# A change to a kernel

A Trainium2 kernel in raw Bass. Each change is traced through the code before it is run; then its result is given, and at the end why.

## The inputs

From the reference program:

~~~python
kernel_name = 'mk_flamingo_gated_d1_seqx_r8_4a3276'
~~~

The reference program's inputs, by name, type and shape:

~~~text
x: float32 [8, 128, 256]
ctx_2048: float32 [8, 128, 256]
g_xattn: float32 [1]
g_ffn: float32 [1]
L0_xattn_wq: float32 [256, 256]
L0_xattn_bq: float32 [256]
L0_xattn_wkv: float32 [512, 256]
L0_xattn_bkv: float32 [512]
L0_xattn_wp: float32 [256, 256]
L0_xattn_bp: float32 [256]
L0_ffn_gate_weight: float32 [64, 256]
L0_ffn_Wg: float32 [64, 176, 256]
L0_ffn_Wu: float32 [64, 176, 256]
L0_ffn_Wd: float32 [64, 256, 176]
L0_ffn_Sg: float32 [352, 256]
L0_ffn_Su: float32 [352, 256]
L0_ffn_Sd: float32 [256, 352]
~~~

## The kernel

This version passes the check below. Parts that the changes do not touch are left out, as marked.

~~~python
import concourse.bass as bass
from concourse import mybir
from contextlib import ExitStack
import numpy as np
P = 128
TILES, TOK, D = 8, 128, 256
T = TILES * TOK
HALF = T // 2
KC = D // P
HEADS, DH = 16, 16
VW = 32
ROWG = 4
HPC = HEADS // KC
EXPERTS, GROUPS, TOPG, TOPK = 64, 8, 3, 6
GSIZE = EXPERTS // GROUPS
CAP = 96
M = 176
MR = M - P
WG = 2 * M
ODD_AT = 64
MAINW = KC * WG + D
MS = 352
# ... lines 23 to 37 stand in the diff
UNIT_BANK = (0, 1, 2, 3, 0, 1, 5, 4)
XQ_BANK = (6, 7, 6, 7)
ST_BANK = 2
Y_BANK = (7,) * (TILES - 2) + (5, 5)
RING = 8
PAIRS = RING // 2
GBUF = 8
OBUF = 8
BEHIND = 4
# ... lines 47 to 49 left out
ROUND = 12582912.0
LOWEST = -87.33
MARK, CHOSEN = 1.0, 2.0
SCALE = 1.0 / float(np.sqrt(DH))
def gated_block(nc, a, out):
# ... lines 55 to 57 left out
    with ctx:
        def sb(name, shape, dt=f32):
            return ctx.enter_context(nc.sbuf_tensor(name, shape, dt))
        def sem(name):
            return ctx.enter_context(nc.semaphore(name))
# ... lines 63 to 65 left out
        parts = dram("parts", (PARTS, D))
        def carver(arena):
            at = [0]
            def cut(n, parts=P):
                at[0] += n
                return arena[0:parts, at[0] - n:at[0]]
            return cut
        stream = sb("stream", [P, 20 * T])
        cut = carver(stream)
        cut(20 * T - 10 * T)
        kEO = cut(KC * TILES * 2 * TOK).rearrange("p (c b j t) -> p c b j t", c=KC, b=TILES, j=2)
        qT = cut(KC * T).rearrange("p (c t) -> p c t", c=KC)
        probs = [cut(HEADS * TOK) for _ in range(2)]
        cut = carver(stream)
        wmain, wrem = [], []
        for _ in range(2):
            wmain += [cut(MAINW) for _ in range(RING)]
            wrem += [cut(D, ODD_AT + MR) for _ in range(PAIRS)]
# ... lines 84 to 91 stand in the diff
        xqT = cut(KC * T).rearrange("p (k t) -> p k t", k=KC)
        w_rows, w_fix = [cut(4 * D).rearrange("p (c h) -> p c h", c=4) for _ in range(2)]
        wkv = cut(KC * 2 * D).rearrange("p (k h) -> p k h", k=KC)
        vpad = cut(TILES * HEADS * VW).rearrange("p (b h e) -> p b h e", b=TILES, h=HEADS)
        headsT = [cut(4 * TOK) for _ in range(2)]
        cut = carver(scratch)
        sact = cut(3 * T)
        sgate = [cut(512) for _ in range(2)]
        key, key2 = [cut(HALF) for _ in range(2)]
        lists = cut(2 * EXPERTS, CAP)
        first, lastm = cut(CAP, CAP), cut(CAP)
        slots = cut(EXPERTS, CAP)
        logit, pexp = [cut(TILES * EXPERTS).rearrange("p (b e) -> p b e", b=TILES) for _ in range(2)]
        eout = cut(TILES * (EXPERTS + 8 - TOPK)).rearrange("p (b e) -> p b e", b=TILES)
        sup = [cut(512) for _ in range(2)]
        gx = [cut(D, CAP) for _ in range(GBUF)]
        rankS = cut(TILES * EXPERTS).rearrange("p (b e) -> p b e", b=TILES)
        third_silu = cut(M, CAP)
        x = sb("x", [P, TILES, D])
        xn = sb("xn", [P, TILES, D])
        xq = sb("xq", [P, TILES, D])
        one_rank = xq[:, 0:2].rearrange("p b h -> p (b h)").rearrange("p (b e) -> p b e", b=TILES)
        ctxT = sb("ctxT", [P, KC, T])
        hT = ctxT
        cut = carver(ctxT[:].rearrange("p k t -> p (k t)"))
# ... lines 117 to 130 left out
        ident = sb("ident", [P, P])
        identb = sb("identb", [P, P], bf16)
        before = sb("before", [P, P])
        beforeb = sb("beforeb", [P, P], bf16)
        lowerb = sb("lowerb", [P, P], bf16)
        onesb = sb("onesb", [P, P], bf16)
        onesf = sb("onesf", [P, P])
        slotc = sb("slotc", [P, 2 + 2 * EXPERTS + 2])
        rowbase, spare = slotc[:, 2:2 + EXPERTS], slotc[:, 2 + EXPERTS:2 + 2 * EXPERTS]
        parity = slotc[:, 2 + 2 * EXPERTS:]
        tokv = xn[:, 0:4].rearrange("p b h -> p (b h)").rearrange("p (i t) -> p i t", i=2)
        zeros = sb("zeros", [P, 2 * D])
# ... lines 143 to 157 left out
        wdiag = sb("wdiag", [P, 2, P])
        wscale = sb("wscale", [P, D])
        oq = sb("oq", [P, TILES, D], bf16)
        oT = [sb(f"oT{i}", [P, KC, P], bf16) for i in range(2)]
        rows = sb("rows", [P, TILES, D])
        cut = carver(rows[:].rearrange("p b h -> p (b h)"))
        gxT = [cut(KC * CAP).rearrange("p (k t) -> p k t", k=KC) for _ in range(2)]
# ... lines 165 to 171 stand in the diff
        rtotal = sb("rtotal", [P, TILES])
        gbest = sb("gbest", [P, TILES, GROUPS + 8 - TOPG])
        gtop = sb("gtop", [P, TILES, 8])
        g8 = sb("g8", [P, TILES, 8])
        e8 = sb("e8", [P, TILES, 8])
        gout = sb("gout", [P, TILES, GROUPS + 8 - TOPG])
        gcap = sb("gcap", [P, TILES, GROUPS])
        cand = sb("cand", [P, TILES, EXPERTS + 8 - TOPK])
        etop = sb("etop", [P, TILES, 8])
        sel = sb("sel", [P, TILES, EXPERTS], bf16)
        selS = sb("selS", [P, HALF], bf16)
        last = sb("last", [P, 4])
        order = sb("order", [2 * EXPERTS, CAP])
        reverse = sb("reverse", [CAP, CAP])
        empty = sb("empty", [CAP, EXPERTS])
        gidx = sb("gidx", [CAP, EXPERTS], u32)
        sidx = sb("sidx", [CAP, EXPERTS], u32)
        sgu = sb("sgu", [P, KC, 2, MS])
        sdn = sb("sdn", [P, 3, D])
        wrank = sb("wrank", [P, TOPK, TILES])
        psum = ctx.enter_context(nc.psum_tensor("psum", [P, 8, 512], f32))
        bank = [psum[:, i] for i in range(8)]
        got_x, got_x2, got_w, got_w2, got_ctx, got_ctx2, got_kv, got_v, got_bias, got_small, got_const, got_gate, got_tokv, got_shared, got_reverse = [
            sem(n) for n in ("got_x", "got_x2", "got_w", "got_w2", "got_ctx", "got_ctx2", "got_kv", "got_v", "got_bias", "got_small", "got_const", "got_gate",
                             "got_tokv", "got_shared", "got_reverse")]
        got_main = [sem(f"got_main{r}") for r in range(2 * RING)]
        got_rows = [sem(f"got_rows{i}") for i in range(GBUF)]
        table_out = sem("table_out")
# ... lines 200 to 206 stand in the diff
        consts_b = sem("consts_b")
        mv_done, bn_done, bn2_done, veps_done, rstd_done, nmr_done, xn_done = [
            sem(n) for n in ("mv_done", "bn_done", "bn2_done", "veps_done", "rstd_done", "nmr_done", "xn_done")]
        xq_done, xqT_psum, xqT_done = sem("xq_done"), sem("xqT_psum"), sem("xqT_done")
        wq_scale, wq_done, w_done, w_psum, wT_done = [sem(n) for n in ("wq_scale", "wq_done", "w_done", "w_psum", "wT_done")]
        unit_psum, unit_done, odd_done, kbias_done = [sem(n) for n in ("unit_psum", "unit_done", "odd_done", "kbias_done")]
        v_psum, v_done = sem("v_psum"), sem("v_done")
        vpad_zero, headsT_done, heads_psum = sem("vpad_zero"), sem("headsT_done"), sem("heads_psum")
        s_psum, max_done, split_done, nm_psum, nm_done, st_psum, exp_done, pv_psum, norm_done, oq_done, att_chain, ors_done, round_done = [
            sem(n) for n in ("s_psum", "max_done", "split_done", "nm_psum", "nm_done", "st_psum", "exp_done",
                             "pv_psum", "norm_done", "oq_done", "att_chain", "ors_done", "round_done")]
        oT_psum, oT_done, y_psum, y1_done, x2_done = [
            sem(n) for n in ("oT_psum", "oT_done", "y_psum", "y1_done", "x2_done")]
        h_done, hT_psum, hT_done, logit_psum, shift_done, pexp_done = [
            sem(n) for n in ("h_done", "hT_psum", "hT_done", "logit_psum", "shift_done", "pexp_done")]
        weight_done, sel_done, selT_psum, key_done, pos_psum, over_done, overT_psum, overT_done = [
            sem(n) for n in ("weight_done", "sel_done", "selT_psum", "key_done", "pos_psum", "over_done",
                             "overT_psum", "overT_done")]
        selS_done, rank_psum, rankS_done, key_made, last_done = [
            sem(n) for n in ("selS_done", "rank_psum", "rankS_done", "key_made", "last_done")]
        slotc_done, lists_done, lists_psum = sem("slotc_done"), sem("lists_done"), sem("lists_psum")
        order_done, slot_psum, idx_done = sem("order_done"), sem("slot_psum"), sem("idx_done")
# ... lines 229 to 238 stand in the diff
        def rem_slot(j):
            return j % (2 * PAIRS)
        units = [("k", 0, 0), ("k", 1, 0), ("k", 0, 1), ("k", 1, 1), ("q", 0, 0), ("q", 1, 0), ("q", 0, 1), ("q", 1, 1)]
        token_rows = lambda t, n: t.rearrange("(a p) h -> p a h", p=P)[:, n]
        block = ctx.enter_context(nc.Block())
        @block.sync
        def _(sp):
            sp.dma_start(x[:, 0:4], a["x"][:, 0:4]).then_inc(got_x, 16)
            sp.dma_start(wkv[:, :, 0:D], a["wkv"][:, :, 0:D]).then_inc(got_kv, 16)
            sp.dma_start(ctxT[:, :, 0:512], a["ctxT"][:, :, 0:512]).then_inc(got_ctx, 16)
            sp.dma_start(x[:, 4:8], a["x"][:, 4:8]).then_inc(got_x2, 16)
            sp.dma_start(w_rows[:, 0:2], a["w_rows"][:, 0:2]).then_inc(got_w, 16)
            sp.dma_start(ctxT[:, :, 512:T], a["ctxT"][:, :, 512:T]).then_inc(got_ctx2, 16)
            sp.dma_start(wkv[:, :, D:2 * D], a["wkv"][:, :, D:2 * D]).then_inc(got_v, 16)
            sp.dma_start(w_rows[:, 2:4], a["w_rows"][:, 2:4]).then_inc(got_w2, 16)
            sp.dma_start(gateT[:], a["gateT"]).then_inc(got_gate, 16)
            sp.dma_start(reverse[:], a["reverse"]).then_inc(got_reverse, 16)
            sp.wait_ge(pool_set, 1)
            sp.dma_start(table[T:ROWS].rearrange("(p a) h -> p (a h)", p=P), zeros[:]).then_inc(table_out, 16)
            sp.dma_start(sgu[:], a["sgu"]).then_inc(got_shared, 16)
            sp.dma_start(sdn[:, 0:2], a["sdn"][0:2 * P].rearrange("(c p) h -> p c h", p=P)).then_inc(got_shared, 16)
            sp.dma_start(sdn[0:SCH[2][1], 2], a["sdn"][2 * P:MS]).then_inc(got_shared, 16)
            def load(e, r):
                sp.dma_start(wmain[r], a["wmain"][e]).then_inc(got_main[r], 16)
            def load_rem(j, r):
                sp.dma_start(wrem[r], a["wrem"][j]).then_inc(got_main[2 * r + 1], 16)
# ... lines 265 to 268 left out
            sp.dma_start(parts[0:TOPK * T].rearrange("(p a b) h -> p a (b h)", p=P, b=2),
                         zeros[:, 0:2 * D].unsqueeze(1).broadcast_to([P, TOPK * T // P // 2, 2 * D])).then_inc(parts_zero, 16)
            sp.wait_ge(oq_done, TILES)
            sp.dma_start(tokv, a["tokv"]).then_inc(got_tokv, 16)
            sp.wait_ge(pv_psum, TILES)
# ... lines 274 to 277 left out
            for b in range(0, TILES, 2):
                sp.wait_ge(h_done, b + 2)
                for n in (b, b + 1):
                    sp.dma_start(table[P * n:P * n + P], rows[:, n]).then_inc(table_out, 16)
            with sp.Fori(0, LAPS) as lap:
                for r in range(2 * RING):
                    if r % 2 == 0:
                        sp.wait_ge(down_psum, lap * (2 * PAIRS) + (r // 2 + 1))
                        sp.nop(nofuse=True)
                    e = bass.ds(lap * (2 * RING) + (2 * RING + r), 1)
                    load_from = a["wmain"][e].squeeze(0)
                    sp.dma_start(wmain[r], load_from).then_inc(got_main[r], 16)
# ... lines 290 to 302 stand in the diff
        def _(pool):
            g = nc.gpsimd
            g.memset(zeros[:], 0.0).then_inc(pool_set, 1)
            g.memset(vpad, 0.0).then_inc(vpad_zero, 1)
            pool.wait_ge(vpad_zero, 1)
            g.memset(vpad[:, :, :, DH:DH + 1], 1.0).then_inc(vpad_zero, 1)
            g.memset(neghalf[:], -0.5).then_inc(pool_set, 1)
            g.memset(onesb[:], 1.0).then_inc(pool_set, 1)
# ... lines 311 to 318 left out
            for i in range(2):
                n = slice(4 * i, 4 * i + 4)
# ... lines 321 to 323 left out
            for i in range(2):
                g.tensor_scalar(w_fix[:, i], w_rows[:, i], wrs[:, i:i + 1], ROUND, ALU.mult, ALU.add).then_inc(wq_done, 1)
            for i in range(2):
                pool.wait_ge(wq_done, 1 + i)
                g.tensor_scalar(w_rows[:, i], w_fix[:, i], ROUND, wsc[:, i:i + 1], ALU.subtract, ALU.mult).then_inc(wq_done, 1)
            pool.wait_ge(got_const, 32)
            g.tensor_copy(identb[:], ident[:]).then_inc(consts_b, 1)
            g.tensor_copy(beforeb[:], before[:]).then_inc(consts_b, 1)
# ... lines 332 to 335 left out
            for b in range(TILES):
                pool.wait_ge(xn_done, b + 1)
                g.tensor_tensor(x[:, b], x[:, b], bvp[:, 1], ALU.add).then_inc(xp_done, 1)
            def residual(m):
                pool.wait_ge(y1_done, m + 1)
                g.tensor_tensor(x[:, m], xq[:, m], x[:, m], ALU.add).then_inc(x2_done, 1)
            def heads_to_int(b):
                pool.wait_ge(ors_done, b + 1)
                g.tensor_scalar(xn[:, b], xq[:, b], ors[:, b:b + 1], ROUND, ALU.mult, ALU.add).then_inc(round_done, 1)
                pool.wait_ge(round_done, b + 1)
                g.tensor_scalar(oq[:, b], xn[:, b], ROUND, None, ALU.subtract).then_inc(oq_done, 1)
# ... lines 347 to 362 left out
            def shared_hidden(u):
                h, c = u // 3, u % 3
                n = SCH[c][1]
                pool.wait_ge(sgate_done, u + 1)
                pool.wait_ge(sup_done, u + 1)
                g.tensor_tensor(sact[0:n, c * T + 512 * h:c * T + 512 * h + 512], sgate[u % 2][0:n], sup[u % 2][0:n], ALU.mult).then_inc(sact_done, 1)
# ... lines 369 to 371 left out
            g.tensor_tensor(key2, selS[:], tokv[:, 1], ALU.mult).then_inc(key_done, 1)
            g.tensor_tensor(first, ident[0:CAP, 0:CAP], slotc[0:CAP, 0:1].broadcast_to([CAP, CAP]), ALU.mult).then_inc(slotc_done, 1)
# ... lines 374 to 377 left out
            def gather(e):
                g.indirect_dma_start(gx[e % GBUF], None, table, bass.IndirectOffsetOnAxis(gidx[:, e:e + 1], 0)).then_inc(got_rows[e % GBUF], 16)
            def scatter(e):
                pool.wait_ge(orow_done, e + 1)
                g.indirect_dma_start(parts, bass.IndirectOffsetOnAxis(sidx[:, e:e + 1], 0), orow[e % OBUF], None).then_inc(out_done[e % OBUF], 16)
            pool.wait_ge(table_out, 16 * (TILES + 1))
            pool.wait_ge(idx_done, 1)
# ... lines 385 to 405 stand in the diff
            act.dma_start(bqk[:], a["bqk"]).then_inc(got_bias, 16)
            act.dma_start(slotc[:], a["consts"][:, 2 * P:]).then_inc(got_bias, 16)
            for i, t in enumerate((ident, before)):
                act.dma_start(t[:], a["consts"][:, P * i:P * i + P]).then_inc(got_const, 16)
            act.dma_start(gates[:], a["gates"].broadcast_to([P, 2])).then_inc(got_small, 16)
            for i in range(2):
                act.dma_start(bvp[:, i], a["bvp"][i:i + 1].broadcast_to([P, D])).then_inc(got_small, 16)
            def unit_out(u):
# ... lines 414 to 417 left out
                else:
                    for j in range(2):
                        s.activation(kEO[:, c, 4 * half:4 * half + 4, j], bank[UNIT_BANK[u]].rearrange("p (b t) -> p b t", b=4), ACT.Identity,
                                     bias=kbias[:, c, j:j + 1], scale=parity[:, j:j + 1]).then_inc((unit_done, odd_done)[j], 1)
            def normalise(b):
                s.activation(xn[:, b], x[:, b], ACT.Identity, bias=nmr[:, b:b + 1], scale=rstd[:, b:b + 1]).then_inc(xn_done, 1)
            def xq_across(j):
                act.wait_ge(xqT_psum, j + 1)
                s.activation(xqT[:, :, 256 * j:256 * j + 256], bank[XQ_BANK[j]][:].rearrange("p (k t) -> p k t", k=KC), ACT.Copy).then_inc(xqT_done, 1)
# ... lines 427 to 437 left out
            s.activation(wqT[:].rearrange("p k (c o) -> p c k o", c=2), bank[4].rearrange("p (c k o) -> p c k o", c=2, k=KC), ACT.Copy).then_inc(wT_done, 1)
# ... lines 439 to 451 left out
            s.activation(wpT[:].rearrange("p k (c o) -> p c k o", c=2), bank[5][:, 0:256].bitcast(bf16).rearrange("p (c k o) -> p c k o", c=2, k=KC), ACT.Copy).then_inc(wT_done, 1)
            def negmax_across(b):
# ... lines 454 to 456 left out
                s.activation(negmaxT[b % 2][:], bank[7][:, 256:256 + TOK // 2].bitcast(bf16), ACT.Copy).then_inc(nm_done, 1)
            def heads_out(b):
# ... lines 459 to 461 left out
                s.activation(headsT[b % 2], bank[6], ACT.Copy).then_inc(headsT_done, 1)
            def heads_row(m):
                act.wait_ge(oT_psum, m + 1)
                s.activation(oT[m % 2][:], bank[6][:, 0:TOK].bitcast(bf16).rearrange("p (k t) -> p k t", k=KC), ACT.Copy).then_inc(oT_done, 1)
            def second_norm(b):
                s.activation(rows[:, b, 0:D], x[:, b], ACT.Identity, bias=nmr[:, b:b + 1], scale=rstd[:, b:b + 1]).then_inc(h_done, 1)
            def h_across(j):
                act.wait_ge(hT_psum, j + 1)
                s.activation(hT[:, :, 256 * j:256 * j + 256], bank[H_BANK[j]][:].rearrange("p (k t) -> p k t", k=KC), ACT.Copy).then_inc(hT_done, 1)
            def silu_gate(u):
                act.wait_ge(sg_psum, u + 1)
                if u >= 2:
                    act.wait_ge(sact_done, u - 1)
                n = SCH[u % 3][1]
                s.activation(sgate[u % 2][0:n], bank[2 * (u % 2)][0:n], ACT.Silu).then_inc(sgate_done, 1)
                s.activation(sup[u % 2][0:n], bank[2 * (u % 2) + 1][0:n], ACT.Copy, scale=tg[0:n, 1:2]).then_inc(sup_done, 1)
            def exponential(b, i):
# ... lines 479 to 481 left out
                s.activation(probs[b % 2].rearrange("p (c r t) -> p r c t", c=KC, r=ROWG)[:, 2 * i:2 * i + 2],
                             psum[:, ST_BANK + 2 * i:ST_BANK + 2 * i + 2].rearrange("p r (c t) -> p r c t", c=KC),
                             ACT.Exp, scale=SCALE).then_inc(exp_done, 1)
# ... lines 485 to 505 left out
            def exponentials(half):
                act.wait_ge(shift_done, half + 1)
                for b in range(4 * half, 4 * half + 4):
                    s.activation(pexp[:, b], logit[:, b], ACT.Exp, accum_out=total[:, b:b + 1]).then_inc(pexp_done, 1)
# ... lines 510 to 519 left out
            s.activation(selS[:], bank[4][:, 0:HALF // 2].bitcast(bf16), ACT.Copy).then_inc(selS_done, 1)
# ... lines 521 to 523 left out
            s.activation(rankS.rearrange("p (h b) e -> p h b e", h=2), bank[6].rearrange("p (b h e) -> p h b e", h=2, e=EXPERTS), ACT.Copy).then_inc(rankS_done, 1)
# ... lines 525 to 527 left out
            s.activation(lists, bank[7][0:CAP, 0:2 * EXPERTS], ACT.Copy).then_inc(lists_done, 1)
            exponentials(0)
            exponentials(1)
            def silu_of(e):
                act.wait_ge(up_psum, e + 1)
                s.activation(silu[e % (LAG + 1)], bank[UP_BANK[e % (LAG + 1)]][0:CAP, 0:M], ACT.Silu).then_inc(silu_done, 1)
            def rows_out(j):
                act.wait_ge(down_psum, j + 1)
                for e in (2 * j, 2 * j + 1):
                    if e >= OBUF:
                        act.wait_ge(out_done[e % OBUF], 16 * (e // OBUF))
                    s.activation(orow[e % OBUF], bank[4 + e % 2][0:CAP, 0:D], ACT.Copy).then_inc(orow_done, 1)
            for e in range(EXPERTS):
# ... lines 541 to 557 stand in the diff
            chain = [0]
            def link(ins):
                chain[0] += 1
                ins.then_inc(dve_chain, 1)
                dve.wait_ge(dve_chain, chain[0])
            def stats(b, done):
                v.bn_stats(stat[:, b], x[:, b]).then_inc(done, 1)
            def norm_scalars(half):
                n = slice(4 * half, 4 * half + 4)
# ... lines 567 to 569 left out
                link(i)
                v.tensor_scalar(veps[:, n], mv[:, n, 1], EPS, None, ALU.add).then_inc(veps_done, 1)
            def norm_shift(half):
                n = slice(4 * half, 4 * half + 4)
                dve.wait_ge(rstd_done, 1 + half)
                v.scalar_tensor_tensor(out=nmr[:, n], in0=mv[:, n, 0], scalar=-1.0, in1=rstd[:, n], op0=ALU.mult, op1=ALU.mult).then_inc(nmr_done, 1)
            def weight_scales(i):
                link(v.tensor_reduce(wamax[:, i:i + 2], w_rows[:, i:i + 2], AX.X, ALU.max, apply_absolute_value=True))
                v.tensor_scalar(wsc[:, i:i + 2], wamax[:, i:i + 2], 1.0 / 127.0, 1e-8, ALU.mult, ALU.max).then_inc(wq_scale, 1)
                dve.wait_ge(wq_scale, i + 1)
                v.reciprocal(wrs[:, i:i + 2], wsc[:, i:i + 2]).then_inc(wq_scale, 1)
            def token_scales(half):
                tiles = range(4 * half, 4 * half + 4)
# ... lines 583 to 589 left out
            def quantise(half):
                for b in range(4 * half, 4 * half + 4):
                    i = v.tensor_scalar(xn[:, b], xn[:, b], qrs[:, b:b + 1], ROUND, ALU.mult, ALU.add)
                    if b % 2:
                        link(i)
                        for n in (b - 1, b):
                            v.tensor_scalar(xq[:, n], xn[:, n], ROUND, qsc[:, n:n + 1], ALU.subtract, ALU.mult).then_inc(xq_done, 1)
# ... lines 597 to 601 left out
            v.tensor_tensor(kbias[:], bqk[:, 2:4].unsqueeze(2).broadcast_to([P, KC, 2]), parity.unsqueeze(1).broadcast_to([P, KC, 2]), ALU.mult).then_inc(kbias_done, 1)
# ... lines 603 to 610 left out
            def values_of(j):
                dve.wait_ge(v_psum, j + 1)
                for b in (2 * j, 2 * j + 1):
                    v.tensor_tensor(vpad[:, b, :, 0:DH], bank[V_BANK[j]][:, D * (b % 2):D * (b % 2) + D].rearrange("p (h d) -> p h d", h=HEADS),
                                    bvp[:, 0].rearrange("p (h d) -> p h d", h=HEADS), ALU.add).then_inc(v_done, 1)
# ... lines 616 to 618 left out
            v.tensor_reduce(pick[:], ident[:].rearrange("p (i h) -> p h i", h=HEADS), AX.X, ALU.max).then_inc(consts_b, 1)
# ... lines 620 to 627 left out
            for j in (2, 3):
                v.tensor_scalar(w_fix[:, j], w_rows[:, j], wrs[:, j:j + 1], ROUND, ALU.mult, ALU.add).then_inc(w_done, 1)
            for i in range(2):
                dve.wait_ge(w_done, 1 + i)
                v.tensor_scalar(wp_int[:, i], w_fix[:, 2 + i], ROUND, None, ALU.subtract).then_inc(w_done, 1)
                v.tensor_scalar(wdiag[:, i], ident[:], wsc[:, 2 + i:3 + i], None, ALU.mult).then_inc(w_done, 1)
            values_of(1)
            dve.wait_ge(tanh_done, 1)
            v.tensor_scalar(bvp[:, 1], bvp[:, 1], tg[:, 0:1], None, ALU.mult).then_inc(tbp_done, 1)
            def maximum(b, i):
                dve.wait_ge(s_psum, b + 1)
                v.tensor_reduce(rowmax[:, b % 2, HPC * i:HPC * (i + 1)].rearrange("p (r n) -> p r n", r=2),
                                psum[:, 2 * i:2 * i + 2].rearrange("p r (n m) -> p r n m", m=TOK), AX.X, ALU.max).then_inc(max_done, 1)
            def split_max(b):
# ... lines 642 to 644 left out
                v.tensor_scalar(negmax[:, u, :, 0:HEADS], four_times, -1.0, None, ALU.mult).then_inc(split_done, 1)
                dve.wait_ge(split_done, 2 * b + 1)
                v.scalar_tensor_tensor(out=negmax[:, u, :, HEADS:2 * HEADS], in0=four_times, scalar=-1.0, in1=negmax[:, u, :, 0:HEADS],
                                       op0=ALU.mult, op1=ALU.subtract).then_inc(split_done, 1)
# ... lines 649 to 651 left out
            def heads_normalised(b, u):
# ... lines 653 to 655 left out
                v.tensor_tensor(xq_flat[:, bass.ds(b * D, D)].rearrange("p (h d) -> p h d", h=HEADS), heads_out[:, :, 0:DH],
                                rden[:, u].unsqueeze(2).broadcast_to([P, HEADS, DH]), ALU.mult).then_inc(norm_done, 1)
# ... lines 658 to 714 left out
            def best_experts(half):
# ... lines 716 to 723 left out
                v.tensor_scalar(sel[:, n], eout[:, n, 0:EXPERTS], CHOSEN, None, ALU.is_equal).then_inc(sel_done, 1)
            def weight_step(i):
# ... lines 726 to 736 left out
                else:
                    v.tensor_reduce(wrank[:, (i - 4) // 2], one_rank, AX.X, ALU.add).then_inc(weight_done, 1)
                    dve.wait_ge(weight_done, (i - 4) // 2 + 1)
# ... lines 740 to 766 left out
            v.tensor_scalar(wscale[:], bank[5][:, 256:512], tg[:, 0:1], None, ALU.mult).then_inc(wT_done, 1)
# ... lines 768 to 777 left out
            v.tensor_scalar(xn[:, b], xq[:, b], ors[:, b:b + 1], ROUND, ALU.mult, ALU.add).then_inc(round_done, 1)
            dve.wait_ge(round_done, b + 1)
            v.tensor_scalar(oq[:, b], xn[:, b], ROUND, None, ALU.subtract).then_inc(oq_done, 1)
# ... lines 781 to 799 left out
            v.tensor_tensor(key, bank[5], selS[:], ALU.mult).then_inc(key_made, 1)
            dve.wait_ge(key_made, 1)
            def round_(r):
                link(v.max(order[:, 8 * r:8 * r + 8], key))
                link(v.match_replace(key, order[:, 8 * r:8 * r + 8], key, 0.0))
            def add_shared(i):
                dve.wait_ge(sd_psum, sum(len(pair) for pair in SD_PAIRS[:i + 1]))
                for b in SD_PAIRS[i]:
                    v.tensor_tensor(x[:, b], bank[SD_AT[b][0]][:, SD_AT[b][1]:SD_AT[b][1] + D], x[:, b], ALU.add).then_inc(base_done, 1)
# ... lines 809 to 812 left out
            link(v.tensor_reduce(last[:, 0:1], key2, AX.X, ALU.max))
            link(v.tensor_scalar(last[:, 1:2], last[:, 0:1], -float(RANK), RANK * (T + 1.0), ALU.mult, ALU.add))
            dve.wait_ge(slotc_done, 1)
            v.scalar_tensor_tensor(out=lastm[:, CAP - 1:CAP], in0=last[:, 0:1], scalar=0.0, in1=last[:, 1:2], op0=ALU.is_gt, op1=ALU.mult).then_inc(last_done, 1)
            dve.wait_ge(slot_psum, 1)
            choice, other = [bank[i][0:CAP, 256:256 + EXPERTS] for i in (7, 0)]
            link(v.tensor_copy(slots, choice))
# ... lines 820 to 830 stand in the diff
                dve.wait_ge(gT_psum, e + 1)
                v.tensor_copy(gxT[e % 2], bank[e % 2][:, 0:KC * CAP].rearrange("p (k t) -> p k t", k=KC)).then_inc(gxT_done, 1)
            def hidden(e):
                dve.wait_ge(silu_done, e + 1)
                v.tensor_tensor(hid[e % (LAG + 1)], silu[e % (LAG + 1)], bank[UP_BANK[e % (LAG + 1)]][0:CAP, M:2 * M], ALU.mult).then_inc(hid_done, 1)
# ... lines 836 to 841 stand in the diff
                if e >= LAG:
                    hidden_across(e - LAG)
# ... lines 844 to 865 stand in the diff
            def unit(u):
                what, c, h = units[u]
                for k in range(KC):
                    w = wkv[:, k, P * c:P * c + P] if what == "k" else wqT[:, k, P * c:P * c + P]
                    src = ctxT if what == "k" else xqT
                    last = t.matmul(bank[UNIT_BANK[u]][:], w, src[:, k, 512 * h:512 * h + 512], start=(k == 0), stop=(k == KC - 1))
# ... lines 872 to 878 left out
            def xq_across(j):
# ... lines 880 to 882 left out
                for k in range(KC):
                    for b in (2 * j, 2 * j + 1):
                        last = t.transpose(bank[XQ_BANK[j]][:, 256 * k + P * (b % 2):256 * k + P * (b % 2) + P], xq[:, b, P * k:P * k + P], ident[:])
# ... lines 886 to 955 left out
            def negmax_across(b):
# ... lines 957 to 961 left out
                t.transpose(bank[7][:, 256:256 + TOK // 2].bitcast(bf16), negmax[:, b % 2].rearrange("p r h -> p (r h)"), identb[:]).then_inc(nm_psum, 1)
# ... lines 963 to 1030 left out
            def shared_up(u, which=(0, 1)):
                h, c = u // 3, u % 3
                m0, n = SCH[c]
# ... lines 1034 to 1091 left out
            pe.wait_ge(sact_done, 3)
# ... lines 1093 to 1097 left out
            t.transpose(bank[7][0:CAP, 0:2 * EXPERTS], order[:], ident[:]).then_inc(lists_psum, 1)
# ... lines 1099 to 1109 left out
            pe.wait_ge(sact_done, 6)
            shared_early(2)
            shared_early(3)
            def rows_across(e):
# ... lines 1114 to 1116 left out
                last.then_inc(gT_psum, 1)
            def up(e):
                slot = main_slot(e)
                loads = 1 + e % 2
                pe.wait_ge(got_main[slot], 16 * loads * (e // (2 * RING) + 1))
                pe.wait_ge(gxT_done, e + 1)
                for k in range(KC):
                    last = t.matmul(bank[UP_BANK[e % (LAG + 1)]][0:CAP, 0:WG], gxT[e % 2][:, k], wgu[slot][:, k], start=(k == 0), stop=(k == KC - 1))
                last.then_inc(up_psum, 1)
            def hidden_across(e):
                rows_at = ODD_AT * (e % 2)
                pe.wait_ge(hid_done, e + 1)
                if e:
                    pe.wait_ge(hidT_done, e)
                t.transpose(bank[6][:, 0:CAP], hid[e % (LAG + 1)][:, 0:P], ident[0:CAP, 0:CAP])
                t.transpose(bank[6][0:rows_at + MR, CAP:2 * CAP], hid[e % (LAG + 1)][:, P - rows_at:M], ident[0:CAP, 0:CAP]).then_inc(hidT_psum, 1)
            def down(j):
                slot = rem_slot(j)
                pe.wait_ge(hidT_done, 2 * j + 2)
                if j:
                    pe.wait_ge(orow_done, 2 * j)
                for e in (2 * j, 2 * j + 1):
                    t.matmul(bank[4 + e % 2][0:CAP, 0:D], hidT[e % 4][:, 0:CAP], wdn[main_slot(e)], start=True, stop=False)
                for e in (2 * j, 2 * j + 1):
                    rows_at = slice(ODD_AT * (e % 2), ODD_AT * (e % 2) + MR)
                    last = t.matmul(bank[4 + e % 2][0:CAP, 0:D], hidT[e % 4][rows_at, CAP:2 * CAP], wrem[slot][rows_at], start=False, stop=True)
# ... lines 1143 to 1149 stand in the diff
                    hidden_across(e - LAG)
                if e + 2 < EXPERTS:
# ... lines 1152 to 1195 stand in the diff
    tok = np.arange(T).reshape(2, 1, HALF)
    tokv = np.repeat(np.stack([RANK * (T - tok), tok + 1], 2), EXPERTS, 1).reshape(P, 2, HALF)
    reverse = np.zeros((CAP, CAP))
    reverse[:CAP - 1, :CAP - 1] = np.eye(CAP - 1)[::-1]
    return c.astype(np.float32), tokv.astype(np.float32), reverse.astype(np.float32)
def kernel(**inputs):
    import concourse.bacc as _bacc
    from concourse.bass_utils import run_bass_kernel_spmd as _run
    g = {k: np.asarray(v) for k, v in inputs.items()}
    n = lambda k: g["L0_" + k]
    lay = np.ascontiguousarray
# ... lines 1207 to 1210 left out
    wgu = np.concatenate([wg, wu], 1).reshape(EXPERTS, WG, KC, P).transpose(0, 3, 2, 1).reshape(EXPERTS, P, KC * WG)
    wrem = np.zeros((EXPERTS // 2, ODD_AT + MR, D), wdn.dtype)
    wrem[:, 0:MR], wrem[:, ODD_AT:] = wdn[0::2, P:], wdn[1::2, P:]
    arrays = {
        "x": lay(g["x"].transpose(1, 0, 2)),
        "ctxT": chunks(g["ctx_2048"].reshape(T, D).T),
        "wkv": chunks(n("xattn_wkv").T),
        "w_rows": lay(np.concatenate([n("xattn_wq").reshape(2, P, D), n("xattn_wp").reshape(2, P, D)]).transpose(1, 0, 2)),
# ... lines 1219 to 1236 left out
~~~

## The check

Each version is built for the chip and then run in the instruction-level simulator with its race detector on. The run must end, and the outputs must be finite and agree with the reference within bounds. A version can fail by a data race, a semaphore race, a deadlock, NaN or inf, wrong values, a read of memory that it has not written, or a refusal by the build. The simulator fills memory that was never written with NaN and refuses most reads of bytes that still belong to an earlier tile.

## Change 1, to the kernel above

~~~diff
--- before.py
+++ after.py
@@ -23,15 +23,15 @@
 SCH = [(0, 128), (128, 128), (256, 96)]
 ROWS = T + 2 * P
 RANK = 16
-SUMMED = 3
-ON_PE = 2
-SUM_BANK = (4, 5, 6, 7, 0, 1, 2, 3)
+PE_TILES, DVE_TILES = (0, 1, 4, 5), (2, 3, 6, 7)
+SUM_BANK = {0: 1, 1: 2, 4: 3, 5: 7}
+CORR_AT = {2: (4, 0), 6: (4, D), 3: (5, 0), 7: (5, D)}
+CORR_STEP = 4
 LASTROW = TOPK * T + EXPERTS * CAP
 PARTS = LASTROW + EXPERTS
 LOGIT_BANK = (7, 6)
-SD_AT = ((4, 0), (4, D), (5, 0), (5, D), (3, 0), (3, D), (6, 0))
-SD_PAIRS = ((2, 3), (0, 1), (4, 5), (6,))
-EARLY_SD = len(SD_AT)
+SD_AT = ((4, 0), (4, D), (5, 0), (5, D), (3, 0), (3, D), (6, 0), (6, D))
+SD_PAIRS = ((2, 3), (0, 1), (4, 5), (6, 7))
 NORM2 = ((0, 4), (4, 7), (7, 8))
 H_BANK = (0, 1, 4, 5)
 V_BANK = (5, 4, 6, 7)
@@ -84,8 +84,8 @@
         wgu = [w[:, 0:KC * WG].rearrange("p (k m) -> p k m", k=KC) for w in wmain]
         wdn = [w[:, KC * WG:] for w in wmain]
         cut = carver(stream)
-        ranked = [cut(TOPK * D) for _ in range(TILES)]
-        overT = cut(T, EXPERTS)
+        ranked = [cut(TILES * D).rearrange("p (b h) -> p b h", b=TILES) for _ in range(TOPK)]
+        overT = cut(TILES // 2 * P).rearrange("p (i t) -> p i t", t=P)
         over = cut(TILES * EXPERTS).rearrange("p (b e) -> p b e", b=TILES)
         scratch = sb("scratch", [P, 10880])
         cut = carver(scratch)
@@ -165,7 +165,10 @@
         hid = [cut(M, CAP) for _ in range(LAG + 1)]
         silu = [cut(M, CAP) for _ in range(LAG)] + [third_silu]
         hidT = [cut(2 * CAP) for _ in range(4)]
-        lastrow = gx[0][0:EXPERTS]
+        lastrow = xq[:, 6]
+        more = xq[:, 2:6].rearrange("p b h -> p (b h)").rearrange("p (i t) -> p i t", t=P)
+        room = scratch[:, 3 * T:3 * T + 16 * P].rearrange("p (i t) -> p i t", t=P)
+        wdiag_of = lambda k, i: room[:, 4 * k + i] if k < 4 else more[:, 4 * (k - 4) + i]
         gateT = sb("gateT", [P, KC, EXPERTS])
         lmax = sb("lmax", [P, TILES])
         total = sb("total", [P, TILES])
@@ -200,7 +203,7 @@
         parts_zero = sem("parts_zero")
         out_done = [sem(f"out_done{i}") for i in range(OBUF)]
         got_last = sem("got_last")
-        got_ranked = [sem(f"got_ranked{b}") for b in range(TILES)]
+        got_ranked = [sem(f"got_ranked{k}") for k in range(TOPK + 1)]
         stored = sem("stored")
         pool_set, dve_chain = sem("pool_set"), sem("dve_chain")
         tanh_done, tbp_done, xp_done = sem("tanh_done"), sem("tbp_done"), sem("xp_done")
@@ -229,10 +232,10 @@
         sup_done = sem("sup_done")
         sg_psum, sgate_done, sact_done, sd_psum, base_done = [
             sem(n) for n in ("sg_psum", "sgate_done", "sact_done", "sd_psum", "base_done")]
-        gT_psum, gxT_done, up_psum, silu_done, hid_done, hidT_psum, hidT_done, down_psum, scaled_done, orow_done, sidx_done = [
+        gT_psum, gxT_done, up_psum, silu_done, hid_done, hidT_psum, hidT_done, down_psum, orow_done, sidx_done = [
             sem(n) for n in ("gT_psum", "gxT_done", "up_psum", "silu_done", "hid_done", "hidT_psum", "hidT_done", "down_psum",
-                             "scaled_done", "orow_done", "sidx_done")]
-        corr_psum, sum_done, y_done, part_done, xr_done = [sem(n) for n in ("corr_psum", "sum_done", "y_done", "part_done", "xr_done")]
+                             "orow_done", "sidx_done")]
+        corr_psum, sum_done, y_psum2, y_done, diag_done = [sem(n) for n in ("corr_psum", "sum_done", "y_psum2", "y_done", "diag_done")]
         LAPS = EXPERTS // (2 * RING) - 1
         def main_slot(e):
             return e % (2 * RING)
@@ -290,13 +293,21 @@
                     if r % 2:
                         j = bass.ds(lap * (2 * PAIRS) + (2 * PAIRS + r // 2), 1)
                         sp.dma_start(wrem[r // 2], a["wrem"][j].squeeze(0)).then_inc(got_main[r], 16)
-            for i in range(OBUF):
-                sp.wait_ge(out_done[i], 16 * (EXPERTS // OBUF))
-            sp.dma_start(lastrow, parts[LASTROW:LASTROW + EXPERTS]).then_inc(got_last, 16)
-            for b in range(TILES):
-                sp.dma_start(ranked[b], parts[TOPK * TOK * b:TOPK * TOK * (b + 1)].rearrange("(p k) h -> p (k h)", k=TOPK)).then_inc(got_ranked[b], 16)
-            for b in range(TILES):
-                sp.wait_ge(y_done, b + 1)
+            def rank_rows(k):
+                return parts[T * k:T * k + T].rearrange("(p b) h -> p b h", b=TILES)
+            first_final = EXPERTS - TOPK
+            for e in range(first_final - OBUF + 1, first_final):
+                sp.wait_ge(out_done[e % OBUF], 16 * (e // OBUF + 1))
+            for k in range(TOPK):
+                e = first_final + k
+                sp.wait_ge(out_done[e % OBUF], 16 * (e // OBUF + 1))
+                if k < TOPK - 1:
+                    sp.dma_start(ranked[k], rank_rows(k)).then_inc(got_ranked[k], 16)
+            for i in range(2):
+                half = slice(TILES // 2 * i, TILES // 2 * (i + 1))
+                sp.dma_start(ranked[TOPK - 1][:, half], rank_rows(TOPK - 1)[:, half]).then_inc(got_ranked[TOPK - 1 + i], 16)
+            for i, b in enumerate(DVE_TILES):
+                sp.wait_ge(sum_done, (TOPK + 1 - 1) * len(DVE_TILES) + i + 1)
                 sp.dma_start(out[b], xn[:, b]).then_inc(stored, 16)
             sp.wait_ge(stored, 16 * TILES)
         @block.gpsimd
@@ -385,21 +396,14 @@
             for e in range(GBUF):
                 gather(e)
             pool.wait_ge(parts_zero, 16)
-            pool.wait_ge(sidx_done, 1)
             for e in range(EXPERTS + BEHIND):
                 if e + GBUF < EXPERTS:
                     pool.wait_ge(gT_psum, e + 1)
                     gather(e + GBUF)
+                if e == BEHIND:
+                    pool.wait_ge(sidx_done, 1)
                 if e >= BEHIND:
                     scatter(e - BEHIND)
-            pool.wait_ge(weight_done, TOPK)
-            pool.wait_ge(base_done, EARLY_SD)
-            for b in range(TILES):
-                pool.wait_ge(got_ranked[b], 16)
-                part = ranked[b][:, D * (TOPK - 1):TOPK * D]
-                g.tensor_scalar(part, part, wrank[:, TOPK - 1, b:b + 1], None, ALU.mult).then_inc(part_done, 1)
-                pool.wait_ge(part_done, b + 1)
-                g.tensor_tensor(x[:, b], x[:, b], part, ALU.add).then_inc(xr_done, 1)
         @block.scalar
         def _(act):
             s = nc.scalar
@@ -541,17 +545,28 @@
                 silu_of(e)
                 if e % 2 == 0 and e >= LAG + 2:
                     rows_out((e - LAG - 2) // 2)
+                first_diag = EXPERTS - len(PE_TILES) * TOPK
+                if e >= first_diag and e % 2:
+                    if e == first_diag + 1:
+                        act.wait_ge(weight_done, TOPK)
+                        act.wait_ge(sact_done, 6)
+                    for n in (e - first_diag - 1, e - first_diag):
+                        k, i = n // len(PE_TILES), n % len(PE_TILES)
+                        b = PE_TILES[i]
+                        s.activation(wdiag_of(k, i), ident[:], ACT.Copy, scale=wrank[:, k, b:b + 1]).then_inc(diag_done, 1)
             for j in range(EXPERTS // 2 - 2, EXPERTS // 2):
                 rows_out(j)
             act.wait_ge(overT_psum, 1)
-            for j in range(2):
-                s.activation(overT[:, 512 * j:512 * j + 512], bank[4 + j][0:EXPERTS], ACT.Copy).then_inc(overT_done, 1)
-            act.wait_ge(weight_done, TOPK)
-            for b in range(TILES):
-                act.wait_ge(got_ranked[b], 16)
-                for k in range(SUMMED, SUMMED + ON_PE):
-                    part = ranked[b][:, D * k:D * k + D]
-                    s.activation(part, part, ACT.Copy, scale=wrank[:, k, b:b + 1]).then_inc(scaled_done, 1)
+            s.activation(overT, bank[6].rearrange("p (i t) -> p i t", t=P), ACT.Copy).then_inc(overT_done, 1)
+            for e in range(EXPERTS - OBUF, EXPERTS):
+                act.wait_ge(out_done[e % OBUF], 16 * (e // OBUF + 1))
+            for i in range(2):
+                act.dma_start(lastrow[EXPERTS * i:EXPERTS * i + EXPERTS], parts[LASTROW:LASTROW + EXPERTS]).then_inc(got_last, 16)
+            for i, b in enumerate(PE_TILES):
+                act.wait_ge(y_psum2, i + 1)
+                s.activation(xn[:, b], bank[SUM_BANK[b]][:, 0:D], ACT.Copy).then_inc(y_done, 1)
+                act.wait_ge(y_done, i + 1)
+                act.dma_start(out[b], xn[:, b]).then_inc(stored, 16)
         @block.vector
         def _(dve):
             v = nc.vector
@@ -820,11 +835,6 @@
             link(v.scalar_tensor_tensor(out=empty[:], in0=slots, scalar=0.0, in1=other, op0=ALU.is_equal, op1=ALU.mult))
             link(v.tensor_tensor(slots, slots, empty[:], ALU.add))
             v.tensor_scalar(gidx[:], slots, -1.0 / RANK, T + 0.4, ALU.mult, ALU.add).then_inc(idx_done, 1)
-            link(v.scalar_tensor_tensor(out=empty[:], in0=slots, scalar=0.0, in1=spare[0:CAP], op0=ALU.is_equal, op1=ALU.mult))
-            dve.wait_ge(idx_done, 1)
-            link(v.scalar_tensor_tensor(out=slots, in0=gidx[:], scalar=float(RANK + TOPK), in1=slots, op0=ALU.mult, op1=ALU.add))
-            link(v.scalar_tensor_tensor(out=slots, in0=slots, scalar=slotc[0:CAP, 0:1], in1=rowbase[0:CAP], op0=ALU.mult, op1=ALU.add))
-            v.tensor_tensor(sidx[:], slots, empty[:], ALU.add).then_inc(sidx_done, 1)
             for i in range(len(SD_PAIRS)):
                 add_shared(i)
             def rows_across(e):
@@ -836,6 +846,24 @@
             def hidden_across(e):
                 dve.wait_ge(hidT_psum, e + 1)
                 v.tensor_copy(hidT[e % 4], bank[6][:, 0:2 * CAP]).then_inc(hidT_done, 1)
+            tile_of = lists[:, 0:EXPERTS]
+            def row_step(i):
+                if i == 0:
+                    link(v.scalar_tensor_tensor(out=empty[:], in0=slots, scalar=0.0, in1=spare[0:CAP], op0=ALU.is_equal, op1=ALU.mult))
+                    dve.wait_ge(idx_done, 1)
+                    link(v.scalar_tensor_tensor(out=slots, in0=gidx[:], scalar=float(RANK), in1=slots, op0=ALU.mult, op1=ALU.add))
+                    link(v.tensor_scalar(tile_of, gidx[:], 1.0 / TOK, -(TOK - 1.0) / (2 * TOK), ALU.mult, ALU.add))
+                elif i == 1:
+                    link(v.tensor_scalar(tile_of, tile_of, ROUND, None, ALU.add))
+                    link(v.tensor_scalar(tile_of, tile_of, ROUND, 1.0 - TOK * TILES, ALU.subtract, ALU.mult))
+                    link(v.scalar_tensor_tensor(out=tile_of, in0=gidx[:], scalar=float(TILES), in1=tile_of, op0=ALU.mult, op1=ALU.add))
+                elif i == 2:
+                    link(v.tensor_scalar(slots, slots, float(RANK * T), float(T), ALU.subtract, ALU.mult))
+                    link(v.tensor_tensor(slots, slots, tile_of, ALU.add))
+                else:
+                    link(v.scalar_tensor_tensor(out=slots, in0=slots, scalar=slotc[0:CAP, 0:1], in1=rowbase[0:CAP], op0=ALU.mult, op1=ALU.add))
+                    v.tensor_tensor(sidx[:], slots, empty[:], ALU.add).then_inc(sidx_done, 1)
+            ROW_STEPS = 4
             for e in range(2):
                 rows_across(e)
             for e in range(EXPERTS):
@@ -844,22 +872,26 @@
                 if e + 2 < EXPERTS:
                     rows_across(e + 2)
                 hidden(e)
+                if e < ROW_STEPS:
+                    row_step(e)
                 if e % 2 and e > RING and (e - RING) // 2 < WEIGHT_STEPS:
                     weight_step((e - RING) // 2)
             for e in range(EXPERTS - LAG, EXPERTS):
                 hidden_across(e)
             dve.wait_ge(pos_psum, 1)
-            v.scalar_tensor_tensor(out=over, in0=bank[6].rearrange("p (b e) -> p b e", b=TILES), scalar=CAP - 1.0, in1=pexp, op0=ALU.is_ge, op1=ALU.mult).then_inc(over_done, 1)
-            for b in range(TILES):
-                dve.wait_ge(got_ranked[b], 16)
-                for k in range(SUMMED):
-                    if k == 0:
-                        dve.wait_ge(xr_done, b + 1)
-                    v.scalar_tensor_tensor(out=xn[:, b], in0=ranked[b][:, D * k:D * k + D], scalar=wrank[:, k, b:b + 1], in1=xn[:, b] if k else x[:, b],
-                                           op0=ALU.mult, op1=ALU.add).then_inc(sum_done, 1)
-                    dve.wait_ge(sum_done, SUMMED * b + k + 1)
-                dve.wait_ge(corr_psum, b + 1)
-                v.tensor_tensor(xn[:, b], xn[:, b], bank[SUM_BANK[b]][:, 0:D], ALU.add).then_inc(y_done, 1)
+            v.scalar_tensor_tensor(out=over, in0=bank[0].rearrange("p (b e) -> p b e", b=TILES), scalar=CAP - 1.0, in1=pexp, op0=ALU.is_ge, op1=ALU.mult).then_inc(over_done, 1)
+            for step in range(TOPK + 1):
+                k = step - (step > CORR_STEP)
+                for i, b in enumerate(DVE_TILES):
+                    if step:
+                        dve.wait_ge(sum_done, (step - 1) * len(DVE_TILES) + i + 1)
+                    if step == CORR_STEP:
+                        dve.wait_ge(corr_psum, 1)
+                        at, col = CORR_AT[b]
+                        v.tensor_tensor(xn[:, b], xn[:, b], bank[at][:, col:col + D], ALU.add).then_inc(sum_done, 1)
+                    else:
+                        dve.wait_ge(got_ranked[k + (k == TOPK - 1 and b >= TILES // 2)], 16)
+                        v.scalar_tensor_tensor(out=xn[:, b], in0=ranked[k][:, b], scalar=wrank[:, k, b:b + 1], in1=xn[:, b] if step else x[:, b], op0=ALU.mult, op1=ALU.add).then_inc(sum_done, 1)
         @block.tensor
         def _(pe):
             t = nc.tensor
@@ -1143,7 +1175,7 @@
                 last.then_inc(down_psum, 1)
             for e in range(2):
                 rows_across(e)
-            pe.wait_ge(base_done, EARLY_SD)
+            pe.wait_ge(base_done, TILES)
             for e in range(EXPERTS):
                 up(e)
                 if e >= LAG:
@@ -1152,44 +1184,57 @@
                     rows_across(e + 2)
                 if e % 2 == 0 and e >= LAG + 2:
                     down((e - LAG - 2) // 2)
+            def positions(tiles):
+                for b in tiles:
+                    dst = bank[0][:, EXPERTS * b:EXPERTS * b + EXPERTS]
+                    for c in range(b):
+                        t.matmul(dst, onesb[:], sel[:, c], start=(c == 0), stop=False)
+                    last = t.matmul(dst, beforeb[:], sel[:, b], start=(b == 0), stop=True)
+                return last
+            positions(range(6))
             hidden_across(EXPERTS - 2)
             down(EXPERTS // 2 - 2)
             hidden_across(EXPERTS - 1)
+            positions(range(6, TILES)).then_inc(pos_psum, 1)
             down(EXPERTS // 2 - 1)
-            for b in range(TILES):
-                dst = bank[6][:, EXPERTS * b:EXPERTS * b + EXPERTS]
-                for c in range(b):
-                    t.matmul(dst, onesb[:], sel[:, c], start=(c == 0), stop=False)
-                last = t.matmul(dst, beforeb[:], sel[:, b], start=(b == 0), stop=True)
-            last.then_inc(pos_psum, 1)
-            pe.wait_ge(orow_done, EXPERTS)
-            pe.wait_ge(sact_done, 6)
             def sum_bank(b):
                 return bank[SUM_BANK[b]][:, 0:D]
-            for b in range(EARLY_SD, TILES):
-                for c, (m0, n) in enumerate(SCH):
-                    t.matmul(sum_bank(b), sact[0:n, c * T + P * b:c * T + P * b + P], sdn[0:n, c], start=(c == 0), stop=False)
-                if b == EARLY_SD:
-                    pe.wait_ge(over_done, 1)
-                    for i in range(TILES):
-                        last = t.transpose(bank[4 + i // 4][0:EXPERTS, P * (i % 4):P * (i % 4) + P], over[:, i], ident[:])
-                    last.then_inc(overT_psum, 1)
-            pe.wait_ge(got_last, 16)
-            pe.wait_ge(overT_done, 2)
-            for b in range(TILES):
-                t.matmul(sum_bank(b), overT[:, P * b:P * b + P], lastrow, start=(b < EARLY_SD), stop=False)
-            for b in range(TILES):
-                pe.wait_ge(scaled_done, ON_PE * (b + 1))
-                for i in range(ON_PE):
-                    k = SUMMED + i
-                    last = t.matmul(sum_bank(b), ident[:], ranked[b][:, D * k:D * k + D], start=False, stop=(i == ON_PE - 1))
-                last.then_inc(corr_psum, 1)
+            def add_rank(k):
+                for i, b in enumerate(PE_TILES):
+                    pe.wait_ge(got_ranked[k + (k == TOPK - 1 and b >= TILES // 2)], 16)
+                    last = t.matmul(sum_bank(b), wdiag_of(k, i), ranked[k][:, b], start=False, stop=(k == TOPK - 1))
+                    if k == TOPK - 1:
+                        last.then_inc(y_psum2, 1)
+            def overflow(b, dst, start):
+                half = slice(EXPERTS * (b % 2), EXPERTS * (b % 2) + EXPERTS)
+                return t.matmul(dst, overT[half, b // 2], lastrow[half], start=start, stop=start)
+            for b in PE_TILES:
+                t.matmul(sum_bank(b), ident[:], x[:, b], start=True, stop=False)
+            pe.wait_ge(over_done, 1)
+            pe.wait_ge(hidT_done, EXPERTS)
+            for i in range(TILES // 2):
+                last = t.transpose(bank[6][:, P * i:P * i + P], over[:, 2 * i:2 * i + 2].rearrange("p b e -> p (b e)"), ident[:])
+            last.then_inc(overT_psum, 1)
+            pe.wait_ge(diag_done, len(PE_TILES) * TOPK)
+            for k in range(3):
+                add_rank(k)
+            pe.wait_ge(overT_done, 1)
+            pe.wait_ge(got_last, 32)
+            pe.wait_ge(orow_done, EXPERTS)
+            for b in DVE_TILES:
+                last = overflow(b, bank[CORR_AT[b][0]][:, CORR_AT[b][1]:CORR_AT[b][1] + D], True)
+            last.then_inc(corr_psum, 1)
+            add_rank(3)
+            for b in PE_TILES:
+                overflow(b, sum_bank(b), False)
+            for k in range(4, TOPK):
+                add_rank(k)
 def constants():
     slot = np.arange(P)
     notlast = np.where(slot == CAP - 1, 0.0, 1.0)
-    rowbase = np.full((P, EXPERTS), -float(RANK * T))
+    rowbase = np.zeros((P, EXPERTS))
     rowbase[CAP - 1] = LASTROW + np.arange(EXPERTS)
-    spare = slot[:, None] + CAP * np.arange(EXPERTS)[None] + 0.0
+    spare = TOPK * T - TILES + slot[:, None] + CAP * np.arange(EXPERTS)[None] + 0.0
     spare[CAP - 1:] = 0.0
     odd = (slot // DH % 2).astype(np.float64)
     c = np.concatenate([np.eye(P), np.triu(np.ones((P, P)), 1), notlast[:, None], 1 - notlast[:, None], rowbase, spare, 1 - odd[:, None], odd[:, None]], 1)
~~~

### Trace

1. The hunks in order.
- Constants: PE_TILES and DVE_TILES split the final sum. SUM_BANK is now 1, 2, 3, 7, CORR_AT uses banks 4 and 5, and SD_AT gains (6, D).
- `stream` recarve: six `ranked` of 2048 columns, `overT` 512 on 128 partitions, `over` 512.
- `lastrow`, `more`, `room`, `wdiag_of`: views of xq and scratch.
- Semaphores: seven `got_ranked`; `y_psum2` and `diag_done` added; `scaled_done`, `part_done`, `xr_done` removed.
- Sync: rank-major loads start after expert 58; stores of DVE tiles.
- Pool: `sidx_done` wait moved to e == 4; final products removed.
- Scalar: diagonals in the loop, one overT copy, lastrow DMAs, stores of PE tiles.
- Vector: row index work moved into `row_step`; the sum goes by rank.
- Tensor: `positions` in bank 0, transposes in bank 6, new sums.
- `constants`: rowbase and spare.

2. Row arithmetic. A filled slot holds 16(T-tok)+r, and gidx = tok. Step 0 gives slots = 16T+r and tile_of = tok/128 - 127/256. For tok 0, 127, 128 this is -0.496, 0.496, 0.504, which ROUND turns into 0, 0, 1. Then tile_of = 8tok - 1023b. With tok = 128b+p this is 8p+b. Step 2 gives rT + 8p+b, exactly the order of `"(p b) h -> p b h"`. An empty slot has gidx 1024, tile 8 and 8192-8184 = 8, and spare starts at 6T-8, so its row is 6T+slot+96e. Slot 95 is multiplied by 0 and takes LASTROW+e. All values stay below 2^24. Closed.

3. Does `tile_of` (lists) clobber a live read? `lists` feeds the slot matmul, and Vector passed `dve.wait_ge(slot_psum, 1)`. The gidx write is awaited by `idx_done`, and each step on slots is linked. Closed.

4. Can Pool's `sidx_done` wait deadlock? Vector reaches row_step(3) after hidden(3). That needs up(3) and gathers up to 5 (rows_across(5)), and gathers 0..7 precede Pool's loop. No scatter is needed, since rows_out waits on out_done only from e = 8. Closed by `for e in range(GBUF)`.

5. Is a rank final when loaded? If ranks count chosen experts in ascending index, rank k can come only from experts up to 63-(5-k) = 58+k. Sync waits experts 51..57 and then 58: slots 3,4,5,6,7,0,1,2 with values 112 for 51..55 and 128 for 56..58. Scatter e+8 cannot issue before scatter e lands, because rows_out waits `out_done[e % OBUF]`; so 112 is unambiguous. Rank 5 waits for 63. The lines that build lowerb and the rank matmul are left out, so the ascending direction is not visible. Later scatters then hit other rows: higher ranks, spare rows or LASTROW. Scatters of different slots already overlap one another on `parts`, with disjoint rows. Zeroing precedes scatters through parts_zero, so unscattered rows read zero.

6. Do early loads hit live weights? MAINW = 960, and a half is 7680+1024 = 8704. Experts 58..63 use slots 10..15, from 8704+1920 = 10624 to 16384, and wrem j 29..31 lie above 16384. Ranks 0..4 fill 0..10240. Slots 0..9 and the lower wrem belong to experts up to 57, whose down precedes orow 58. Rank 5, 10240..12288, touches slots 9, 10 and 11, and waits for expert 63. Closed.

7. `over` is 12800..13312, inside slot 12 (12544..13504), expert 60. Vector writes it after pos_psum, attached to a matmul after down(30), the last user of slot 12. The Trainium skill (TensorE) says matmuls complete in program order, so down(30) has ended. `overT`, 12288..12800, touches slots 11 and 12 and is written after the transposes, behind down(31). Closed.

8. Scratch room: sact ends at 3072, sgate takes 3072..4096, key and key2 4096..5120. Room is 3072..5120. Scalar waits `sact_done` 6, which frees sgate, and `weight_done` 6, which follows Vector's linked reads of key and key2. `more` is xq tiles 2..5 and lastrow is tile 6, while one_rank is tiles 0..1. Pool's residual reads of xq precede the second norm and so all expert work. Some weight_step lines are left out; the printed ones use one_rank only.

9. Diagonal counts: first_diag = 40. e = 41 writes n = 0,1; e = 51 writes 10,11; e = 63 writes 22,23. Sum 24, equal to the PE wait. The rank-5 weight comes from i = 14 or 15, at e = 37 or 39, before Vector could need silu 41. No cycle.

10. Shared tile 7: SD_PAIRS sum to 8 and base_done reaches TILES. Bank 6 columns 256..511 hold it, read before `pe.wait_ge(base_done, TILES)` lets the expert loop touch bank 6. The body of shared_early is left out, but sact_done 6 stands before pair 3.

11. PSUM at the tail. Bank 0: up(63) waited gxT_done 64, so its reader has ended before `positions`. Groups run one after another, so each start clears no open group. Bank 1 is free by the same wait. The UP_BANK line is left out; whichever banks they are, hidden_across(63) waited hid_done 64, after both readers. Bank 6 transposes wait `hidT_done` 64. Banks 4 and 5 wait `orow_done` 64. The four sum groups sit in four separate banks, each with one start.

12. overflow uses partitions 0..63 or 64..127 by parity. Do different row tiles meet in one bank? Bank 4 gets tiles 2 and 6, both even; bank 5 gets 3 and 7, both odd. The sum banks get one overflow each. The second start in bank 4 clears bits, not data. The transpose of over tiles 2i, 2i+1 puts the even tile at 0..63, matching `half`, and lastrow is loaded twice, with got_last 32 as the total. Closed.

13. Vector sum: steps 0..3 use k 0..3, step 4 the correction, steps 5 and 6 k 4 and 5. Increments total 28, and stores wait 25..28. got_ranked index 6 serves tiles 6 and 7. Each step waits for its own tile. Vector's correction read touches banks 4 and 5 after corr_psum, and PE then writes only 1, 2, 3, 7.

14. Scalar's end: out_done 56..63 at 128, lastrow DMAs, then y_psum2 i+1 and a bank PE has finished. Each store waits y_done. Stored: 4+4 DMAs, 128, the only wait. PE waits for got_last, which needs all scatters, which need orow 64 from Scalar's earlier rows_out; no cycle.

15. Forecast: no printed line yields a fault. The riskiest new access is Sync's read of rank 0 while scatters 59..63 run; `first_final = EXPERTS - TOPK` closes it given ascending ranks, and the overlap with weights closes at 10240 < 10624. Remaining doubt lies in the hidden rank direction and in how overlapping indirect writes are tracked. A pass is expected.

Verdict before the run: it passes the check (chance of passing: 77 in 100).

### Result

The version passed the check. It also gave the right result on a Trainium2 chip.

## Why change 1 passed

A near version failed with a data race:

~~~text
PsumBankConflict: PSUM bank conflict (core 0): PE WRITE(psum) and the earlier PE WRITE(psum) both use PSUM bank 4, partitions 0-31, and nothing orders them: the earlier instruction is PE instruction #1245 and engine PE is only synchronized with PE instructions through #1232. PSUM collision: two Tensor Engine matmuls from different row tiles (stationary operands at SBUF partitions 0 and 64, tiling mode 64x128) write the same PSUM bank quadrant (partitions 0-127 and 0-127) without ordering. The PE array runs different row tiles of one tiling mode concurrently; on trn2 this is NRT error 1004 (PSUM_COLLISION) at 4 or more fp32 columns per matmul and silently wrong sums at 1-2 columns.
[cut]
~~~

From that version to this one:

~~~diff
--- before.py
+++ after.py
@@ -26,5 +26,5 @@
 PE_TILES, DVE_TILES = (0, 1, 4, 5), (2, 3, 6, 7)
 SUM_BANK = {0: 1, 1: 2, 4: 3, 5: 7}
-CORR_AT = {2: (4, 0), 3: (4, D), 6: (5, 0), 7: (5, D)}
+CORR_AT = {2: (4, 0), 6: (4, D), 3: (5, 0), 7: (5, D)}
 CORR_STEP = 4
 LASTROW = TOPK * T + EXPERTS * CAP
~~~

The place most easily broken is the overflow correction of the DVE tiles. `overflow` contracts over 64 partitions, and `half` starts at 0 for an even tile and at 64 for an odd one, so the matmuls fall in two row tiles of the PE array. `for b in DVE_TILES` issues tiles 2, 3, 6, 7 with no wait between them. What keeps this right is `CORR_AT = {2: (4, 0), 6: (4, D), 3: (5, 0), 7: (5, D)}`: bank 4 gets only start 0, bank 5 only start 64.

The near version differs only in that line. It put tiles 2 and 3 in bank 4, and 6 and 7 in bank 5. Its message names bank 4, stationary operands at partitions 0 and 64 and mode 64x128, which fits `overflow(2, ...)` followed by `overflow(3, ...)`; the pair is likely, since only an instruction id is given. Separate columns did not help, because the conflict goes by bank and quadrant.

The rule comes from the message and from the Trainium skill on PSUM: different row tiles may not write one bank at the same time, and software must order them. The PE tiles are safe because each has its own bank in `SUM_BANK` and receives one overflow matmul.

The trace in hindsight. The forecast was right. Step 12 decided it: it asked whether different row tiles meet in one bank, and closed that with tiles 2 and 6 in bank 4 and tiles 3 and 7 in bank 5, the property the near version lacked. The recount agrees on 10240 against 10624 in stream, 24 diagonals, 28 sum increments and 128 on `stored`.

Step 5 rested on an ascending rank order whose lines are left out; steps 8, 10 and 11 also touched hidden lines. The right results in the simulator and on the chip support the early rank loads in step 5 and its disjoint scatter rows. Step 15 named that read as the riskiest access, though the near failure lay in step 12's place.

To carry over. When matmuls contract over 64 partitions starting at 0 or 64, list for each PSUM bank the start partitions of all those issued with no wait between them. Two different starts of one tiling mode in one bank and quadrant, when nothing orders them, conflict even at disjoint columns.
